# A change to a kernel

A Trainium2 kernel in raw Bass. Each change is traced through the code before it is run; then its result is given, and at the end why.

## The inputs

From the reference program:

~~~python
kernel_name = 'mk_conv_seq_d1_conv_nhwc96_fe286c'
_drawn_inputs = setup_inputs
def setup_inputs(seed: int = 0):
    np.random.seed(seed)
    _w = jnp.asarray
    def _rec_inputs():
        import jax
        import jax.numpy as jnp
        _gk = jax.random.key(seed)
        x = -9.26e-05 + 0.9999 * jax.random.normal(jax.random.fold_in(_gk, 1), (8, 512, 96, 96), jnp.float32)
        return x
    x = _rec_inputs()
    def _L0_conv_setup():
        import jax, jax.numpy as jnp
        import numpy as np
        B, C, H, W = (8, 512, 96, 96)
        CQ = C // 8
        NEG = jnp.float32(1e+30)
        ks = jax.random.split(jax.random.key(seed), 8)
        s = 0.05
        return {'x': jax.random.normal(ks[0], (B, C, H, W), jnp.float32), 'Wq': jax.random.normal(ks[1], (CQ, C), jnp.float32) * s, 'bq': jnp.zeros((CQ,), jnp.float32), 'Wk': jax.random.normal(ks[2], (CQ, C), jnp.float32) * s, 'bk': jnp.zeros((CQ,), jnp.float32), 'Wv': jax.random.normal(ks[3], (C, C), jnp.float32) * s, 'bv': jnp.zeros((C,), jnp.float32), 'gamma': jnp.full((1,), 0.1, jnp.float32)}
    _L0_conv_all = _L0_conv_setup()
    _L0_conv_in = {k: v for k, v in _L0_conv_all.items() if k in ('Wq', 'bq', 'Wk', 'bk', 'Wv', 'bv', 'gamma', )}
    del _L0_conv_all
    return {
        "x": x,
        "L0_conv_Wq": _L0_conv_in["Wq"],
        "L0_conv_bq": _L0_conv_in["bq"],
        "L0_conv_Wk": _L0_conv_in["Wk"],
        "L0_conv_bk": _L0_conv_in["bk"],
        "L0_conv_Wv": _L0_conv_in["Wv"],
        "L0_conv_bv": _L0_conv_in["bv"],
        "L0_conv_gamma": _L0_conv_in["gamma"],
    }
def setup_inputs(seed=0):
    import zlib
    import numpy as np
    out = dict(_drawn_inputs(seed))
    spreads = {'L0_conv_bq': (0.0, 0.321), 'L0_conv_bk': (0.0, 0.8), 'L0_conv_bv': (0.0, 0.8)}
    factors = {}
    for name, (base, spread) in spreads.items():
        noise = np.random.default_rng([zlib.crc32(name.encode()), seed]).standard_normal(out[name].shape)
        drawn = base * np.exp(spread * noise) if base else spread * noise
        out[name] = jnp.asarray(drawn.astype(out[name].dtype))
    for name, factor in factors.items():
        out[name] = (out[name] * factor).astype(out[name].dtype)
    return out
~~~

## The kernel

This version passes the check below. Parts that the changes do not touch are left out, as marked.

~~~python
from contextlib import ExitStack
import concourse.bass as bass
from concourse import mybir
# ... lines 4 to 9 stand in the diff
N = 96
POS = N * N
ROWS = 4
CP = ROWS * N
CHUNKS = N // ROWS
ERING = 4
PRING = 3
PIECE = 2
PIECES = N // PIECE
# ... lines 19 to 25 stand in the diff
def a_chunks(n):
    return [2 * (n - A_FIRST), 2 * (n - A_FIRST) + 1] if A_FIRST <= n <= A_LAST else []
def b_groups(n):
# ... lines 29 to 32 left out
def criss_cross_attention(nc, x, x_col, x_row, wqk_t, wv_t, bqk, bv, gamma, out):
    B = x.shape[0]
    C = wv_t.shape[0]
    CT = C // P
    CQ = wqk_t.shape[1] // 2
    assert x.shape[1] == CHUNKS and x.shape[2] == P and x.shape[3] == CT * CP and 2 * CQ == P
# ... lines 39 to 45 stand in the diff
            return (at or ctx).enter_context(nc.sbuf_tensor(name, shape, dt))
        def sem(name):
            return ctx.enter_context(nc.semaphore(name))
# ... lines 49 to 58 stand in the diff
            Sx_first = sb("Sx_first", [P, 2, CT, CP], F32R, s2)
            raw_v = sb("raw_v", [P, CT, C], F32, s2)
            raw_qk = sb("raw_qk", [P, CT, P], F32, s2)
        Y = sb("Y", [P, CHUNKS + 1, CT, CP])
        SX_SLOTS, E_SLOT, KQ_SLOT, KG_SLOT = (2, 3), 4, 5, 11
        Wv_hi = sb("Wv_hi", [P, CT, C], F32R)
        Wv_lo = sb("Wv_lo", [P, CT, C], F32R)
        Wqk_hi = sb("Wqk_hi", [P, CT, P], F32R)
        Wqk_lo = sb("Wqk_lo", [P, CT, P], F32R)
        XT_r = sb("XT_r", [P, RRING, PIECE, C])
# ... lines 69 to 88 stand in the diff
            return Sx_first if a == 0 and m % 2 else Sx
        def qk_ps(a, m):
            return bank[3] if a == 0 and m % 2 else bank[5]
        def er_ps(a, m):
# ... lines 93 to 98 stand in the diff
        wqk_in, wv_in, small_in = sem("wqk_in"), sem("wv_in"), sem("small_in")
        w_hi_made, w_lo_made, gbv_made = sem("w_hi_made"), sem("w_lo_made"), sem("gbv_made")
        ident_made, zeros_made = sem("ident_made"), sem("zeros_made")
        xt_zeroed, kg_zeroed = sem("xt_zeroed"), sem("kg_zeroed")
        xa_in = [sem(f"xa_in{j}") for j in range(2)]
        xa_first_in = [sem(f"xa_first_in{j}") for j in range(4)]
        x_hi_made, x_lo_made, x_half_used = sem("x_hi_made"), sem("x_lo_made"), sem("x_half_used")
        qk_summed, kq_evicted = sem("qk_summed"), sem("kq_evicted")
        q_gathered, k_gathered = sem("q_gathered"), sem("k_gathered")
        e_summed, e_maxed, e_shifted = sem("e_summed"), sem("e_maxed"), sem("e_shifted")
# ... lines 109 to 117 stand in the diff
        c_moved_dve, c_moved_act, r_added = sem("c_moved_dve"), sem("c_moved_act"), sem("r_added")
        y_hi_made, y_lo_made = sem("y_hi_made"), sem("y_lo_made")
        proj_summed, out_made = sem("proj_summed"), sem("out_made")
# ... lines 121 to 129 stand in the diff
            return n + START[s]
        def e_no(a, i):
            return a * (2 * CHUNKS) + i + 1
        def p_no(b, i):
            return b * (2 * CHUNKS) + i + 1
        def o_no(b, i):
            return b * (2 * N) + i + 1
        def out_landed(eng, b, n):
            eng.wait_ge(out_stored[n % 2], past(out_stored[n % 2], 16 * (b * (CHUNKS // 2) + n // 2 + 1)))
        def e_landed(eng, a, i):
            eng.wait_ge(e_stored[i % ERING], past(e_stored[i % ERING], 16 * (a * (2 * CHUNKS // ERING) + i // ERING + 1)))
# ... lines 141 to 147 left out
        def _(sp):
            for s in by_dma:
                sp.sem_inc(s, START[s])
            def load_xa(a, m):
                if m >= 2:
                    sp.wait_ge(x_lo_made, past(x_lo_made, (a * CHUNKS + m - 1) * HALVES))
                else:
                    out_landed(sp, a - 1, m)
                sp.dma_start(XA[:, m % 2, :, :].rearrange("p t n -> p (t n)"), x[a, m, :, :]).then_inc(xa_in[m % 2], 16)
            def load_xa_first(m):
                if m >= 4:
                    sp.wait_ge(x_lo_made, past(x_lo_made, (m - 3) * HALVES))
# ... lines 160 to 176 stand in the diff
                    sp.wait_ge(o_summed, past(o_summed, o_no(b, -1)))
                elif i < CRING:
                    sp.wait_ge(proj_summed, past(proj_summed, b * (CHUNKS * CT)))
                else:
                    sp.wait_ge(o_summed, past(o_summed, o_no(b, (i - CRING) * PIECE + PIECE - 1)))
                sp.dma_start(column_piece(i)[0:N, :, :], x_col[b, :, i * PIECE:(i + 1) * PIECE, :])\
                    .then_inc(xtc_in[i % CRING], 16)
            def load_xtr(b, i):
                if i < RRING:
                    sp.wait_ge(o_summed, past(o_summed, o_no(b, (PIECES - CRING + i) * PIECE + PIECE - 1)))
                else:
                    sp.wait_ge(o_summed, past(o_summed, o_no(b, N + (i - RRING) * PIECE + PIECE - 1)))
                sp.dma_start(XT_r[0:N, i % RRING, :, :], x_row[b, :, i * PIECE:(i + 1) * PIECE, :])\
                    .then_inc(xtr_in[i % RRING], 16)
            def load_xres(b, n):
                if n in (0, CHUNKS - 1):
                    sp.wait_ge(x_lo_made, past(x_lo_made, min(b + (1 if n == 0 else 2), B) * CHUNKS * HALVES))
                    out_landed(sp, b - 1 if n == 0 else b, CHUNKS - 1 if n == 0 else 0)
                else:
                    sp.wait_ge(y_lo_made, past(y_lo_made, (b * CHUNKS + n) * HALVES))
                sp.dma_start(Y[:, out_slot(n), :, :].rearrange("p t n -> p (t n)"), x[b, n, :, :])\
                    .then_inc(xres_in[n % 2], 16)
            def store_out(b, n):
                sp.wait_ge(out_made, past(out_made, (b * CHUNKS + n + 1) * CT))
# ... lines 201 to 220 left out
            def row_stage(b, more):
# ... lines 222 to 226 left out
                for n in range(CHUNKS):
                    a_now = a_chunks(n) if more else []
                    b_now = b_groups(n) if more else []
# ... lines 230 to 281 left out
            def last(b):
# ... lines 283 to 285 left out
            for j in range(2):
                sp.wait_ge(out_stored[j], past(out_stored[j], 16 * (CHUNKS // 2) * B))
        @block.gpsimd
        def _(pool):
            for s in by_pool:
                pool.sem_inc(s, START[s])
            def gather_k(a, g):
                if g == 0:
                    pool.wait_ge(kq_evicted, past(kq_evicted, (a + 1) * CHUNKS))
                    pool.wait_ge(kg_zeroed, a + 1)
                pool.wait_ge(e_summed, past(e_summed, e_no(a, CHUNKS + g - 2)))
# ... lines 297 to 299 left out
            def zero_kg(a, before=True):
                if before:
                    out_landed(pool, a - 1, KG_SLOT)
                    pool.wait_ge(p_scaled, past(p_scaled, p_no(a - 1, CHUNKS + B_FIRST + 3)))
                nc.gpsimd.memset(Kg[CQ:P, :, :], 0.0).then_inc(kg_zeroed, 1)
# ... lines 305 to 321 stand in the diff
            def column_stage(b):
                for i in range(PRING):
                    scale(b, i)
                zero_xt(b)
                for g in range(CHUNKS):
                    scale(b, g + PRING)
            def row_stage(b, more):
                scale(b, CHUNKS + 3)
                for n in range(CHUNKS):
                    b_now = b_groups(n) if more else []
# ... lines 332 to 345 left out
            def prologue():
                nc.gpsimd.memset(ident[:, :], 0.0).then_inc(ident_made, 1)
                pool.wait_ge(ident_made, 1)
                nc.gpsimd.affine_select(out=ident[:, :], in_=ident[:, :], compare_op=ALU.not_equal, fill=1.0,
                                        base=0, pattern=[[-1, N]], channel_multiplier=1).then_inc(ident_made, 1)
# ... lines 351 to 366 left out
            def last(b):
# ... lines 368 to 371 left out
        def _(act):
            for s in by_act:
                act.sem_inc(s, START[s])
            def round_x(a, m):
# ... lines 376 to 382 left out
                for h, cts in enumerate(halves):
                    if h == 0:
                        act.wait_ge(x_half_used, past(x_half_used, a * CHUNKS + m + 1 - turns(a)))
                    else:
                        act.wait_ge(qk_summed, past(qk_summed, a * CHUNKS + m + 1 - turns(a)))
                    nc.scalar.activation(sx(a, m)[:, 0, cts, :], xa(a, m)[:, cts, :], ACT.Copy).then_inc(x_hi_made, 1)
            def evict_kq(a, m, before=True):
                ps = qk_ps(a, m)
                act.wait_ge(qk_summed, past(qk_summed, a * CHUNKS + m + 1))
                act.wait_ge(e_summed, past(e_summed, e_no(a, m - 2)))
                if m % 4 == 0 and before:
                    out_landed(act, a - 1, KQ_SLOT + m // 4)
                nc.scalar.activation(KQ[:, m * CP:(m + 1) * CP], ps[:, 0:CP], ACT.Identity, bias=bqk_sb[:, :])
                nc.scalar.activation(Q[0:CQ, m % 2, :], ps[CQ:P, 0:CP], ACT.Identity, bias=bqk_sb[CQ:P, :])\
# ... lines 397 to 403 stand in the diff
                    act.wait_ge(kq_evicted, past(kq_evicted, (a + 1) * CHUNKS))
                act.wait_ge(e_summed, past(e_summed, e_no(a, CHUNKS + g - 2)))
# ... lines 406 to 423 stand in the diff
                if n == 0:
# ... lines 425 to 435 stand in the diff
                for i in range(ERING):
# ... lines 437 to 449 stand in the diff
                    if a_now:
                        evict_kq(b + 1, a_now[0])
                        round_x(b + 1, a_now[1])
                        exponentials(b + 1, a_now[0])
                        evict_kq(b + 1, a_now[1])
                    if more and n + 1 == A_FIRST:
# ... lines 456 to 458 left out
                    if b_now and b_now[0] == 0:
                        gather_q(b + 1, 0)
                        gather_q(b + 1, 1)
                    for g in b_now[:3]:
                        if g + 2 < CHUNKS:
                            gather_q(b + 1, g + 2)
# ... lines 465 to 472 stand in the diff
                        if g + 2 < CHUNKS:
# ... lines 474 to 479 stand in the diff
                nc.scalar.activation(Wqk_hi[:, :, :], raw_qk[:, :, :], ACT.Copy).then_inc(w_hi_made, 1)
                round_x(0, 0)
                round_x(0, 1)
                act.wait_ge(small_in, 48)
                for m in range(CHUNKS):
                    evict_kq(0, m, before=False)
# ... lines 486 to 491 left out
                gather_q(0, 1)
                for g in range(CHUNKS):
# ... lines 494 to 499 stand in the diff
                row_stage(b, True)
            def last(b):
                column_stage(b)
                row_stage(b, False)
            batches(act, prologue, whole, last)
        @block.vector
        def _(dve):
            for s in by_dve:
                dve.sem_inc(s, START[s])
            def low_x(a, m):
                for h, cts in enumerate(halves):
                    dve.wait_ge(x_hi_made, past(x_hi_made, (a * CHUNKS + m) * HALVES + h + 1))
                    nc.vector.tensor_tensor(sx(a, m)[:, 1, cts, :], xa(a, m)[:, cts, :],
                                            sx(a, m)[:, 0, cts, :].bitcast(F32), ALU.subtract).then_inc(x_lo_made, 1)
            def low_y(b, n, h):
                dve.wait_ge(y_hi_made, past(y_hi_made, (b * CHUNKS + n) * HALVES + h + 1))
                nc.vector.tensor_tensor(Sy[:, 1, halves[h], :], Y[:, n + 1, halves[h], :],
                                        Sy[:, 0, halves[h], :].bitcast(F32), ALU.subtract).then_inc(y_lo_made, 1)
            def shift(a, i, before=True):
# ... lines 519 to 532 stand in the diff
                if along:
# ... lines 534 to 578 stand in the diff
                at = Y[:, n + 1, :, r * N:(r + 1) * N]
                nc.vector.tensor_tensor(at, or_ps[i % RBANKS][:, 0:CT * N].rearrange("p (t n) -> p t n", t=CT), at,
                                        ALU.add).then_inc(r_added, 1)
            def finish(b, n, c):
                dve.wait_ge(proj_summed, past(proj_summed, (b * CHUNKS + n) * CT + c + 1))
                if c == 0:
                    j = n % 2
                    dve.wait_ge(xres_in[j], past(xres_in[j], 16 * (b * (CHUNKS // 2) + n // 2 + 1)))
                at = Y[:, out_slot(n), c, :]
# ... lines 588 to 604 stand in the diff
                low_y(b, 0, 1)
                add_row(b, 1, 2)
                add_row(b, 1, 3)
                for n in range(CHUNKS):
# ... lines 609 to 614 stand in the diff
                    if b_now and b_now[0]:
                        sum_z(b + 1, CHUNKS + b_now[0] - 1)
                    if a_now:
                        low_x(b + 1, a_now[1])
                        shift(b + 1, a_now[0])
                    if b_now:
# ... lines 621 to 635 stand in the diff
                            low_x(b + 1, a_now[1] + 1)
                        shift(b + 1, a_now[1])
                    if b_now:
# ... lines 639 to 645 stand in the diff
                    if n + 2 < CHUNKS:
                        add_row(b, n + 2, 0)
                    if n + 1 < CHUNKS:
# ... lines 649 to 655 stand in the diff
                        add_row(b, n + 2, 2)
                        add_row(b, n + 2, 3)
                    if a_now:
                        sum_z(b + 1, a_now[1])
                    for g in b_now[4:]:
                        shift(b + 1, CHUNKS + g)
                        sum_z(b + 1, CHUNKS + g - 1)
            def prologue():
                dve.wait_ge(w_hi_made, 1)
                nc.vector.tensor_tensor(Wqk_lo[:, :, :], raw_qk[:, :, :], Wqk_hi[:, :, :].bitcast(F32),
                                        ALU.subtract).then_inc(w_lo_made, 1)
# ... lines 667 to 678 left out
                nc.vector.tensor_tensor(Wv_lo[:, :, :], raw_v[:, :, :], Wv_hi[:, :, :].bitcast(F32), ALU.subtract)\
                    .then_inc(w_lo_made, 1)
                dve.wait_ge(small_in, 48)
                nc.vector.tensor_scalar(bv_sb[:, :], bv_sb[:, :], gamma_sb[:, 0:1], None, ALU.mult)\
# ... lines 683 to 695 stand in the diff
            def last(b):
                column_stage(b)
                row_stage(b, False)
            batches(dve, prologue, whole, last)
        @block.tensor
        def _(pe):
            for s in by_pe:
                pe.sem_inc(s, START[s])
            def project_kq(a, m):
                ps = qk_ps(a, m)
                pe.wait_ge(kq_evicted, past(kq_evicted, a * CHUNKS + m + 1 - turns(a)))
                if m == 0:
                    pe.wait_ge(f_made, past(f_made, a * 2))
                for ct in range(CT):
                    if ct % (CT // HALVES) == 0:
                        pe.wait_ge(x_lo_made, past(x_lo_made, (a * CHUNKS + m) * HALVES + ct // (CT // HALVES) + 1))
                    for n, (w, lo) in enumerate(((Wqk_hi, 0), (Wqk_hi, 1), (Wqk_lo, 0))):
                        last = nc.tensor.matmul(ps[:, 0:CP], w[:, ct, :], sx(a, m)[:, lo, ct, :],
                                                start=(ct == 0 and n == 0), stop=(ct == CT - 1 and n == 2))
                    if ct == CT // HALVES - 1:
                        last.then_inc(x_half_used, 1)
                last.then_inc(qk_summed, 1)
            def row_energies(a, m):
                pe.wait_ge(kq_evicted, past(kq_evicted, a * CHUNKS + m + 1))
                pe.wait_ge(e_shifted, past(e_shifted, e_no(a, m - turns(a))))
                for r in range(ROWS):
                    last = nc.tensor.matmul(er_ps(a, m)[0:N, r * N:(r + 1) * N], Q[:, m % 2, r * N:(r + 1) * N],
                                            KQ[:, m * CP + r * N:m * CP + (r + 1) * N], start=True, stop=True)
                last.then_inc(e_summed, 1)
            def column_energies(a, g):
                pe.wait_ge(q_gathered, past(q_gathered, a * CHUNKS + g + 1))
                pe.wait_ge(k_gathered, past(k_gathered, a * CHUNKS + g + 1))
                pe.wait_ge(e_shifted, past(e_shifted, e_no(a, CHUNKS + g - 2)))
                for r in range(ROWS):
                    last = nc.tensor.matmul(ec_ps[g % 2][0:N, r * N:(r + 1) * N], Q[:, g % 2, r * N:(r + 1) * N],
                                            Kg[:, g % 2, r * N:(r + 1) * N], start=True, stop=True)
# ... lines 732 to 754 stand in the diff
                moved = c_moved_act if r % 2 else c_moved_dve
                pe.wait_ge(moved, past(moved, b * (N // 2) + (i - CBANKS) // 2 + 1))
                for ct in range(CT):
                    last = nc.tensor.matmul(oc_ps[i % CBANKS][:, ct * N:(ct + 1) * N],
                                            column_piece(j)[:, u, ct * P:(ct + 1) * P], Pt[:, g % 2, r * N:(r + 1) * N],
                                            start=True, stop=True)
                last.then_inc(o_summed, 1)
            def attend_row(b, n, r):
# ... lines 763 to 775 stand in the diff
                    last = nc.tensor.matmul(or_ps[i % RBANKS][:, ct * N:(ct + 1) * N],
                                            XT_r[:, j % RRING, u, ct * P:(ct + 1) * P],
                                            Pt[:, n % 2, r * N:(r + 1) * N], start=True, stop=True)
                last.then_inc(o_summed, 1)
            def project(b, n, c):
                pe.wait_ge(out_made, past(out_made, (b * CHUNKS + n) * CT + c - 1))
                at = slice(c * P, (c + 1) * P)
                for ct in range(CT):
                    if c == 0 and ct % (CT // HALVES) == 0:
                        pe.wait_ge(y_lo_made, past(y_lo_made, (b * CHUNKS + n) * HALVES + ct // (CT // HALVES) + 1))
                    for k, (w, lo) in enumerate(((Wv_hi, 0), (Wv_hi, 1), (Wv_lo, 0))):
                        last = nc.tensor.matmul(proj_ps[c % 2][:, 0:CP], w[:, ct, at], Sy[:, lo, ct, :],
# ... lines 788 to 805 stand in the diff
                    a_now = a_chunks(n) if more else []
                    b_now = b_groups(n) if more else []
                    turn_now = more and n == CHUNKS - 1
                    if a_now:
                        project_kq(b + 1, a_now[0])
                    project(b, n, 0)
                    if a_now:
# ... lines 813 to 819 stand in the diff
                        project_kq(b + 1, a_now[1])
                    if b_now:
                        column_energies(b + 1, b_now[1])
                    project(b, n, 2)
                    if a_now:
                        row_energies(b + 1, a_now[1])
# ... lines 826 to 835 stand in the diff
                    if b_now:
                        column_energies(b + 1, b_now[3])
# ... lines 838 to 842 left out
            def prologue():
# ... lines 844 to 850 left out
                for g in range(CHUNKS):
                    column_energies(0, g)
# ... lines 853 to 859 stand in the diff
            def last(b):
                column_stage(b)
                row_stage(b, False)
            batches(pe, prologue, whole, last)
def kernel(**inputs):
# ... lines 865 to 869 left out
    B, C, H, W = x.shape
# ... lines 871 to 888 left out
~~~

## The check

Each version is built for the chip and then run in the instruction-level simulator with its race detector on. The run must end, and the outputs must be finite and agree with the reference within bounds. A version can fail by a data race, a semaphore race, a deadlock, NaN or inf, wrong values, a read of memory that it has not written, or a refusal by the build. The simulator fills memory that was never written with NaN and refuses most reads of bytes that still belong to an earlier tile.

## Change 1, to the kernel above

~~~diff
--- before.py
+++ after.py
@@ -4,6 +4,7 @@
 ALU = mybir.AluOpType
 ACT = mybir.ActivationFunctionType
 AX_X = mybir.AxisListType.X
+AX_XY = mybir.AxisListType.XY
 F32 = mybir.dt.float32
 F32R = mybir.dt.float32r
 P = 128
@@ -19,7 +20,9 @@
 CRING = 6
 RRING = 3
 CBANKS = 4
-RBANKS = 3
+RBANKS = 4
+BLOCK = 32
+BLOCKS = N // BLOCK
 A_FIRST, A_LAST = 6, 17
 B_FIRST, B_LAST = 18, 22
 B_EACH = 5
@@ -39,7 +42,7 @@
     HALVES = 2
     halves = [slice(h * CT // HALVES, (h + 1) * CT // HALVES) for h in range(HALVES)]
     SLOT = CT * CP
-    e_dram = nc.dram_tensor("e_scratch", (2, B, N, N, N), F32, kind="Internal").ap()
+    e_dram = nc.dram_tensor("e_scratch", (2, B, CHUNKS, BLOCKS, N, ROWS * BLOCK), F32, kind="Internal").ap()
     ctx = ExitStack()
     with ctx:
         def sb(name, shape, dt=F32, at=None):
@@ -49,10 +52,12 @@
         with ExitStack() as s1:
             XA = sb("XA", [P, 2, CT, CP], F32, s1)
             Sx = sb("Sx", [P, 2, CT, CP], F32R, s1)
-            E = sb("E", [P, ERING, ROWS, N], F32, s1)
+            E = sb("E", [P, ERING, CP], F32, s1)
             KQ = sb("KQ", [P, POS], F32, s1)
             Kg = sb("Kg", [P, 2, CP], F32, s1)
             st = sb("st", [P, 4, N], F32, s1)
+            mx_c = sb("mx_c", [P, N], F32, s1)
+            zs_c = sb("zs_c", [P, N], F32, s1)
         with ExitStack() as s2:
             sb("below_first", [P, 12, CT, CP], F32, s2)
             XA_first = sb("XA_first", [P, 2, CT, CP], F32, s2)
@@ -69,20 +74,21 @@
         with ExitStack() as s3:
             XT_c = sb("XT_c", [P, CRING - RRING, PIECE, C], F32, s3)
         Sy = sb("Sy", [P, 2, CT, CP], F32R)
-        Pe = sb("Pe", [N, PRING, ROWS, N])
+        Pe = sb("Pe", [N, PRING, CP])
         Pt = sb("Pt", [P, 2, CP])
         Q = sb("Q", [P, 2, CP])
-        mx = sb("mx", [N, 2, N])
-        zs = sb("zs", [N, 2, N])
-        F = sb("F", [N, 2, N])
+        with ExitStack() as s4:
+            mx_r = sb("mx_r", [N, N], F32, s4)
+            zs_r = sb("zs_r", [N, N], F32, s4)
+        F = sb("F", [N, 2, BLOCKS, N])
         ident = sb("ident", [N, N])
         bqk_sb = sb("bqk_sb", [P, 1])
         gamma_sb = sb("gamma_sb", [P, 1])
         bv_sb = sb("bv_sb", [P, CT])
         bank = [ctx.enter_context(nc.psum_tensor(f"bank{i}", [P, 512], F32)) for i in range(8)]
-        oc_ps, or_ps, proj_ps = (*bank[0:3], bank[5]), bank[0:RBANKS], bank[3:5]
-        ec_ps, t_ps = bank[5:7], bank[7]
-        st_ps, f_ps = bank[5], bank[6]
+        oc_ps, or_ps, proj_ps = (*bank[0:3], bank[5]), (bank[7], *bank[0:3]), bank[3:5]
+        ec_ps, st_ps = bank[5:7], bank[7][0:N, 0:2 * N].rearrange("p (k n) -> p k n", k=2)
+        f_ps = (bank[6][0:N, 0:BLOCKS * N], bank[7][0:N, 2 * N:(2 + BLOCKS) * N])
         def xa(a, m):
             return XA_first[:, m % 4 - 2, :, :] if a == 0 and m % 4 >= 2 else XA[:, m % 2, :, :]
         def sx(a, m):
@@ -93,6 +99,16 @@
             return bank[4] if a == 0 and m % 2 else bank[6]
         def turns(a):
             return 2 if a == 0 else 1
+        def mx(along):
+            return mx_r[:, :] if along else mx_c[0:N, :]
+        def zs(along):
+            return zs_r[:, :] if along else zs_c[0:N, :]
+        def by_row(at):
+            return at.rearrange("p (b r f) -> p r b f", b=BLOCKS, r=ROWS)
+        def by_block(at):
+            return at.rearrange("p (b r f) -> p b r f", b=BLOCKS, r=ROWS)
+        def per_block(at):
+            return at.rearrange("k (p q) -> k q p", q=BLOCKS).unsqueeze(2).to_broadcast((N, BLOCKS, BLOCKS, BLOCK))
         def column_piece(i):
             j = i % CRING
             return XT_r[:, j, :, :] if j < RRING else XT_c[:, j - RRING, :, :]
@@ -109,9 +125,9 @@
         e_exped, c_masked, z_summed = sem("e_exped"), sem("c_masked"), sem("z_summed")
         e_stored = [sem(f"e_stored{j}") for j in range(ERING)]
         st_turned, st_step, st_exped = sem("st_turned"), sem("st_step"), sem("st_exped")
-        f_turned, f_made = sem("f_turned"), sem("f_made")
+        f_chooser, f_ready, f_turned, f_made = sem("f_chooser"), sem("f_ready"), sem("f_turned"), sem("f_made")
         p_in = [sem(f"p_in{j}") for j in range(PRING)]
-        p_scaled, p_turned, pt_made = sem("p_scaled"), sem("p_turned"), sem("pt_made")
+        p_scaled, p_turned = sem("p_scaled"), sem("p_turned")
         xtc_in = [sem(f"xtc_in{j}") for j in range(CRING)]
         xtr_in = [sem(f"xtr_in{j}") for j in range(RRING)]
         o_summed = sem("o_summed")
@@ -121,9 +137,9 @@
         xres_in = [sem(f"xres_in{j}") for j in range(2)]
         out_stored = [sem(f"out_stored{j}") for j in range(2)]
         by_dma = (*xa_in, *xa_first_in, *e_stored, *p_in, *xtc_in, *xtr_in, *xres_in, *out_stored)
-        by_pe = (x_half_used, qk_summed, e_summed, p_turned, o_summed, proj_summed)
-        by_act = (x_hi_made, kq_evicted, q_gathered, e_exped, pt_made, c_moved_act, y_hi_made)
-        by_dve = (x_lo_made, e_maxed, e_shifted, z_summed, c_moved_dve, r_added, y_lo_made, out_made, f_made)
+        by_pe = (x_half_used, qk_summed, e_summed, o_summed, proj_summed)
+        by_act = (x_hi_made, kq_evicted, q_gathered, e_exped, c_moved_act, y_hi_made)
+        by_dve = (x_lo_made, e_maxed, e_shifted, z_summed, p_turned, c_moved_dve, r_added, y_lo_made, out_made, f_made)
         by_pool = (k_gathered, c_masked, p_scaled)
         START = {**{s: 16 for s in by_dma}, **{s: 8 for s in (*by_pe, *by_act, *by_dve, *by_pool)}}
         def past(s, n):
@@ -160,17 +176,20 @@
                 sp.dma_start(xa(0, m).rearrange("p t n -> p (t n)"), x[0, m, :, :]).then_inc(xa_first_in[m % 4], 16)
             def store_row_energies(a, m):
                 sp.wait_ge(e_exped, past(e_exped, e_no(a, m)))
-                sp.dma_start(e_dram[1, a, :, m * ROWS:(m + 1) * ROWS, :], E[0:N, m % ERING, :, :])\
+                sp.dma_start(e_dram[1, a, m, :, :, :].rearrange("b i x -> i b x"),
+                             E[0:N, m % ERING, :].rearrange("p (b x) -> p b x", b=BLOCKS))\
                     .then_inc(e_stored[m % ERING], 16)
             def store_column_energies(a, g):
                 sp.wait_ge(c_masked, past(c_masked, a * CHUNKS + g + 1))
-                sp.dma_start(e_dram[0, a, :, g * ROWS:(g + 1) * ROWS, :], E[0:N, g % ERING, :, :])\
+                sp.dma_start(e_dram[0, a, g, :, :, :].rearrange("b i x -> i b x"),
+                             E[0:N, g % ERING, :].rearrange("p (b x) -> p b x", b=BLOCKS))\
                     .then_inc(e_stored[g % ERING], 16)
             def load_p(b, i):
                 along, n = i // CHUNKS, i % CHUNKS
                 sp.wait_ge(p_turned, past(p_turned, p_no(b, i - PRING)))
                 e_landed(sp, b, n if along else CHUNKS + n)
-                sp.dma_start(Pe[:, i % PRING, :, :], e_dram[along, b, :, n * ROWS:(n + 1) * ROWS, :])\
+                sp.dma_start(Pe[:, i % PRING, :],
+                             e_dram[along, b, n, :, :, :].rearrange("b (p q) x -> (b p) (q x)", q=BLOCKS))\
                     .then_inc(p_in[i % PRING], 16)
             def load_xtc(b, i):
                 if i < RRING:
@@ -305,17 +324,18 @@
                 pool.wait_ge(kg_zeroed, a + 1)
             def mask(a, g):
                 pool.wait_ge(e_exped, past(e_exped, e_no(a, CHUNKS + g)))
-                at = E[0:N, g % ERING, :, :]
+                at = by_block(E[0:N, g % ERING, :])
                 nc.gpsimd.affine_select(out=at, in_=at, compare_op=ALU.not_equal, fill=0.0, base=0,
-                                        pattern=[[0, ROWS], [-1, N]], channel_multiplier=1).then_inc(c_masked, 1)
+                                        pattern=[[-BLOCK, BLOCKS], [0, ROWS], [-1, BLOCK]], channel_multiplier=1)\
+                    .then_inc(c_masked, 1)
             def scale(b, i):
                 along, n = i // CHUNKS, i % CHUNKS
                 if n == 0:
                     pool.wait_ge(f_made, past(f_made, b * 2 + along + 1))
                 pool.wait_ge(p_in[i % PRING], past(p_in[i % PRING], 16 * (b * (2 * CHUNKS // PRING) + i // PRING + 1)))
-                f = F[:, along, n * ROWS:(n + 1) * ROWS].unsqueeze(2).to_broadcast((N, ROWS, N))
-                nc.gpsimd.tensor_tensor(Pe[:, i % PRING, :, :], Pe[:, i % PRING, :, :], f, ALU.mult)\
-                    .then_inc(p_scaled, 1)
+                f = F[:, along, :, n * ROWS:(n + 1) * ROWS].unsqueeze(3).to_broadcast((N, BLOCKS, ROWS, BLOCK))
+                at = by_block(Pe[:, i % PRING, :])
+                nc.gpsimd.tensor_tensor(at, at, f, ALU.mult).then_inc(p_scaled, 1)
             def zero_xt(b):
                 pool.wait_ge(proj_summed, past(proj_summed, b * (CHUNKS * CT)))
                 nc.gpsimd.memset(XT_c[N:P, :, :, :], 0.0).then_inc(xt_zeroed, 1)
@@ -397,7 +417,7 @@
                     .then_inc(kq_evicted, 1)
             def exponentials(a, i):
                 act.wait_ge(e_shifted, past(e_shifted, e_no(a, i)))
-                at = E[0:N, i % ERING, :, :]
+                at = E[0:N, i % ERING, :]
                 nc.scalar.activation(at, at, ACT.Exp).then_inc(e_exped, 1)
             def gather_q(a, g):
                 if g == 0:
@@ -406,18 +426,11 @@
                 src = KQ[CQ:P, :].rearrange("p (h w) -> p w h", w=N)[:, g * ROWS:(g + 1) * ROWS, :]
                 nc.scalar.activation(Q[0:CQ, g % 2, :].rearrange("p (w h) -> p w h", w=ROWS), src, ACT.Copy)\
                     .then_inc(q_gathered, 1)
-            def copy_turned(b, i):
-                act.wait_ge(p_turned, past(p_turned, p_no(b, i)))
-                act.wait_ge(o_summed, past(o_summed, o_no(b, (i - 2) * ROWS + ROWS - 1)))
-                nc.scalar.activation(Pt[0:N, i % 2, :], t_ps[0:N, 0:CP], ACT.Copy).then_inc(pt_made, 1)
             def move_column(b, i):
                 act.wait_ge(o_summed, past(o_summed, o_no(b, i)))
                 to = Y[:, 1:, :, :].rearrange("p n t (r w) -> p t n r w", w=N)[:, :, :, :, i]
-                for t in range(CT):
-                    last = nc.scalar.activation(
-                        to[:, t, :, :], oc_ps[i % CBANKS][:, t * N:(t + 1) * N].rearrange("p (n r) -> p n r", r=ROWS),
-                        ACT.Copy)
-                last.then_inc(c_moved_act, 1)
+                nc.scalar.activation(to, oc_ps[i % CBANKS][:, 0:CT * N].rearrange("p (t n r) -> p t n r", t=CT, r=ROWS),
+                                     ACT.Copy).then_inc(c_moved_act, 1)
             def round_y(b, n):
                 act.wait_ge(r_added, past(r_added, b * N + (n + 1) * ROWS))
                 act.wait_ge(proj_summed, past(proj_summed, (b * CHUNKS + n) * CT))
@@ -425,11 +438,14 @@
                     act.wait_ge(o_summed, past(o_summed, o_no(b, N - 1)))
                 for cts in halves:
                     nc.scalar.activation(Sy[:, 0, cts, :], Y[:, n + 1, cts, :], ACT.Copy).then_inc(y_hi_made, 1)
+            def choose_factors(a):
+                act.wait_ge(e_summed, past(e_summed, e_no(a, 2 * CHUNKS - 1)))
+                nc.scalar.activation(Kg[0:N, 0, 0:BLOCKS * N].rearrange("k (q b p) -> k q b p", q=BLOCKS, b=BLOCKS),
+                                     per_block(ident[:, :]), ACT.Copy).then_inc(f_chooser, 1)
             def factors(a):
-                act.wait_ge(st_step, a * 8 + 3)
+                act.wait_ge(st_step, a * 7 + 3)
                 nc.scalar.activation(st[0:N, 1:3, :], st[0:N, 1:3, :], ACT.Exp).then_inc(st_exped, 1)
             def column_stage(b):
-                copy_turned(b, 0)
                 for j in range(2):
                     out_landed(act, b - 1, CHUNKS - 3 + j)
                 act.wait_ge(y_lo_made, past(y_lo_made, b * CHUNKS * HALVES))
@@ -437,13 +453,10 @@
                     e_landed(act, b, 2 * CHUNKS - ERING + i)
                 act.wait_ge(f_made, past(f_made, b * 2 + 2))
                 for g in range(CHUNKS):
-                    copy_turned(b, g + 1)
                     move_column(b, g * ROWS + 1)
                     move_column(b, g * ROWS + 3)
             def row_stage(b, more):
-                copy_turned(b, CHUNKS + 1)
                 round_y(b, 0)
-                copy_turned(b, CHUNKS + 2)
                 for n in range(CHUNKS):
                     a_now = a_chunks(n) if more else []
                     b_now = b_groups(n) if more else []
@@ -465,8 +478,6 @@
                         exponentials(b + 1, CHUNKS + g)
                     if n + 1 < CHUNKS:
                         round_y(b, n + 1)
-                    if n + 3 < CHUNKS:
-                        copy_turned(b, CHUNKS + n + 3)
                     if a_now:
                         exponentials(b + 1, a_now[1])
                     for g in b_now[3:]:
@@ -474,6 +485,7 @@
                             gather_q(b + 1, g + 2)
                         exponentials(b + 1, CHUNKS + g)
                 if more:
+                    choose_factors(b + 1)
                     factors(b + 1)
             def prologue():
                 act.wait_ge(wqk_in, 16)
@@ -494,6 +506,8 @@
                     if g + 2 < CHUNKS:
                         gather_q(0, g + 2)
                     exponentials(0, CHUNKS + g)
+                act.wait_ge(ident_made, 2)
+                choose_factors(0)
                 factors(0)
             def whole(b):
                 column_stage(b)
@@ -519,14 +533,17 @@
                 along, n = 1 - i // CHUNKS, i % CHUNKS
                 src = er_ps(a, n) if along else ec_ps[n % 2]
                 ps = src[0:N, 0:CP].rearrange("p (r n) -> p r n", r=ROWS)
-                m = mx[:, along, n * ROWS:(n + 1) * ROWS]
+                m = mx(along)[:, n * ROWS:(n + 1) * ROWS]
                 dve.wait_ge(e_summed, past(e_summed, e_no(a, i)))
+                if i == CHUNKS and before:
+                    out_landed(dve, a - 1, KG_SLOT)
                 nc.vector.tensor_reduce(m, ps, AX_X, ALU.max).then_inc(e_maxed, 1)
                 if i == 0 and before:
                     out_landed(dve, a - 1, E_SLOT)
                 e_landed(dve, a, i - ERING)
                 dve.wait_ge(e_maxed, past(e_maxed, e_no(a, i)))
-                nc.vector.tensor_tensor(E[0:N, i % ERING, :, :], ps, m.unsqueeze(2).to_broadcast((N, ROWS, N)),
+                nc.vector.tensor_tensor(by_row(E[0:N, i % ERING, :]), ps.rearrange("p r (b f) -> p r b f", b=BLOCKS),
+                                        m.unsqueeze(2).unsqueeze(3).to_broadcast((N, ROWS, BLOCKS, BLOCK)),
                                         ALU.subtract).then_inc(e_shifted, 1)
             def sum_z(a, i):
                 along, n = 1 - i // CHUNKS, i % CHUNKS
@@ -534,45 +551,48 @@
                     dve.wait_ge(e_exped, past(e_exped, e_no(a, i)))
                 else:
                     dve.wait_ge(c_masked, past(c_masked, a * CHUNKS + n + 1))
-                nc.vector.tensor_reduce(zs[:, along, n * ROWS:(n + 1) * ROWS], E[0:N, i % ERING, :, :], AX_X, ALU.add)\
+                nc.vector.tensor_reduce(zs(along)[:, n * ROWS:(n + 1) * ROWS], by_row(E[0:N, i % ERING, :]), AX_XY, ALU.add)\
                     .then_inc(z_summed, 1)
             def factors(a, before=True):
-                turned = st_ps[0:N, 0:2 * N].rearrange("p (k n) -> p k n", k=2)
                 dve.wait_ge(st_turned, a + 1)
+                dve.wait_ge(e_maxed, past(e_maxed, e_no(a, 2 * CHUNKS - 1)))
                 if before:
                     out_landed(dve, a - 1, KG_SLOT)
-                nc.vector.tensor_tensor(st[0:N, 0, :], turned[:, 0, :], mx[:, 0, :], ALU.max).then_inc(st_step, 1)
-                dve.wait_ge(st_step, a * 8 + 1)
-                nc.vector.tensor_tensor(st[0:N, 1, :], mx[:, 0, :], st[0:N, 0, :], ALU.subtract).then_inc(st_step, 1)
-                nc.vector.tensor_tensor(st[0:N, 2, :], turned[:, 0, :], st[0:N, 0, :], ALU.subtract)\
-                    .then_inc(st_step, 1)
-            def factors_of_columns(a):
-                turned = st_ps[0:N, 0:2 * N].rearrange("p (k n) -> p k n", k=2)
-                steps = a * 8
+                nc.vector.tensor_tensor(st[0:N, 0, :], st_ps[:, 0, :], mx(0), ALU.max).then_inc(st_step, 1)
+                dve.wait_ge(st_step, a * 7 + 1)
+                nc.vector.tensor_tensor(st[0:N, 1, :], mx(0), st[0:N, 0, :], ALU.subtract).then_inc(st_step, 1)
+                nc.vector.tensor_tensor(st[0:N, 2, :], st_ps[:, 0, :], st[0:N, 0, :], ALU.subtract).then_inc(st_step, 1)
+            def factors_ready(a):
+                steps = a * 7
+                dve.wait_ge(st_exped, a + 1)
+                nc.vector.tensor_tensor(st[0:N, 3, :], st_ps[:, 1, :], st[0:N, 2, :], ALU.mult).then_inc(st_step, 1)
                 dve.wait_ge(z_summed, past(z_summed, e_no(a, 2 * CHUNKS - 1)))
-                dve.wait_ge(st_exped, a + 1)
-                nc.vector.tensor_tensor(st[0:N, 3, :], turned[:, 1, :], st[0:N, 2, :], ALU.mult).then_inc(st_step, 1)
-                nc.vector.tensor_tensor(st[0:N, 0, :], st[0:N, 1, :], zs[:, 0, :], ALU.mult).then_inc(st_step, 1)
+                nc.vector.tensor_tensor(st[0:N, 0, :], st[0:N, 1, :], zs(0), ALU.mult).then_inc(st_step, 1)
                 dve.wait_ge(st_step, steps + 5)
                 nc.vector.tensor_tensor(st[0:N, 0, :], st[0:N, 0, :], st[0:N, 3, :], ALU.add).then_inc(st_step, 1)
-                nc.vector.tensor_scalar(st[0:N, 1:3, :], st[0:N, 1:3, :], gamma_sb[0:N, 0:1], None, ALU.mult)\
-                    .then_inc(st_step, 1)
+                nc.vector.tensor_scalar(st[0:N, 1:3, :], st[0:N, 1:3, :], gamma_sb[0:N, 0:1], None, ALU.mult)
+                dve.wait_ge(st_step, steps + 6)
+                nc.vector.reciprocal(st[0:N, 3, :], st[0:N, 0, :]).then_inc(st_step, 1)
                 dve.wait_ge(st_step, steps + 7)
-                nc.vector.reciprocal(st[0:N, 3, :], st[0:N, 0, :]).then_inc(st_step, 1)
-                dve.wait_ge(st_step, steps + 8)
+                nc.vector.tensor_tensor(st[0:N, 1, :], st[0:N, 1, :], st[0:N, 3, :], ALU.mult).then_inc(f_ready, 1)
+                nc.vector.tensor_tensor(
+                    Kg[0:N, 1, 0:BLOCKS * N].rearrange("k (q b p) -> k q b p", q=BLOCKS, b=BLOCKS),
+                    per_block(st[0:N, 2, :]), per_block(st[0:N, 3, :]), ALU.mult).then_inc(f_ready, 1)
+            def take_factors(a, along):
+                dve.wait_ge(f_turned, a * 2 + along + 1)
                 dve.wait_ge(p_scaled, past(p_scaled, p_no(a, -1)))
-                nc.vector.tensor_tensor(F[:, 0, :], st[0:N, 1, :], st[0:N, 3, :], ALU.mult).then_inc(f_made, 1)
-                nc.vector.tensor_tensor(st[0:N, 0, :], st[0:N, 2, :], st[0:N, 3, :], ALU.mult).then_inc(f_turned, 1)
-            def factors_of_rows(a):
-                dve.wait_ge(f_turned, a * 2 + 2)
-                nc.vector.tensor_copy(F[:, 1, :], f_ps[0:N, 0:N]).then_inc(f_made, 1)
+                nc.vector.tensor_copy(F[:, along, :, :], f_ps[along].rearrange("p (q n) -> p q n", q=BLOCKS))\
+                    .then_inc(f_made, 1)
+            def turn(b, i):
+                dve.wait_ge(p_scaled, past(p_scaled, p_no(b, i)))
+                dve.wait_ge(o_summed, past(o_summed, o_no(b, (i - 2) * ROWS + ROWS - 1)))
+                nc.vector.transpose(Pt[0:N, i % 2, :].rearrange("j (r p q) -> j q r p", r=ROWS, q=BLOCKS),
+                                    by_block(Pe[:, i % PRING, :])).then_inc(p_turned, 1)
             def move_column(b, i):
                 dve.wait_ge(o_summed, past(o_summed, o_no(b, i)))
                 to = Y[:, 1:, :, :].rearrange("p n t (r w) -> p t n r w", w=N)[:, :, :, :, i]
-                for t in range(CT):
-                    last = nc.vector.tensor_copy(
-                        to[:, t, :, :], oc_ps[i % CBANKS][:, t * N:(t + 1) * N].rearrange("p (n r) -> p n r", r=ROWS))
-                last.then_inc(c_moved_dve, 1)
+                nc.vector.tensor_copy(to, oc_ps[i % CBANKS][:, 0:CT * N].rearrange("p (t n r) -> p t n r", t=CT, r=ROWS))\
+                    .then_inc(c_moved_dve, 1)
             def add_row(b, n, r):
                 i = n * ROWS + r
                 dve.wait_ge(o_summed, past(o_summed, o_no(b, N + i)))
@@ -588,17 +608,22 @@
                 nc.vector.scalar_tensor_tensor(at, proj_ps[c % 2][:, 0:CP], bv_sb[:, c:c + 1], at,
                                                op0=ALU.add, op1=ALU.add).then_inc(out_made, 1)
             def column_stage(b):
+                turn(b, 0)
+                take_factors(b, 1)
                 for j in range(2):
                     out_landed(dve, b - 1, CHUNKS - 3 + j)
                 for i in range(ERING):
                     e_landed(dve, b, 2 * CHUNKS - ERING + i)
                 for g in range(CHUNKS):
+                    turn(b, g + 1)
                     move_column(b, g * ROWS)
                     move_column(b, g * ROWS + 2)
             def row_stage(b, more):
+                turn(b, CHUNKS + 1)
                 dve.wait_ge(c_moved_act, past(c_moved_act, (b + 1) * (N // 2)))
                 for r in range(ROWS):
                     add_row(b, 0, r)
+                turn(b, CHUNKS + 2)
                 add_row(b, 1, 0)
                 low_y(b, 0, 0)
                 add_row(b, 1, 1)
@@ -609,6 +634,10 @@
                     a_now = a_chunks(n) if more else []
                     b_now = b_groups(n) if more else []
                     turn_now = more and n == CHUNKS - 1
+                    if turn_now:
+                        shift(b + 1, 2 * CHUNKS - 1)
+                        sum_z(b + 1, 2 * CHUNKS - 2)
+                        factors(b + 1)
                     finish(b, n, 0)
                     if more and n + 1 == A_FIRST:
                         low_x(b + 1, 0)
@@ -621,15 +650,15 @@
                         shift(b + 1, CHUNKS + b_now[0])
                     if turn_now:
                         sum_z(b + 1, 2 * CHUNKS - 1)
-                        factors(b + 1)
+                        factors_ready(b + 1)
                     finish(b, n, 1)
                     if b_now:
                         shift(b + 1, CHUNKS + b_now[1])
                         sum_z(b + 1, CHUNKS + b_now[0])
-                    if turn_now:
-                        factors_of_columns(b + 1)
                     if a_now:
                         sum_z(b + 1, a_now[0])
+                    if n + 3 < CHUNKS:
+                        turn(b, CHUNKS + n + 3)
                     finish(b, n, 2)
                     if a_now:
                         if a_now[1] + 1 < CHUNKS:
@@ -639,7 +668,7 @@
                         shift(b + 1, CHUNKS + b_now[2])
                         sum_z(b + 1, CHUNKS + b_now[1])
                     if turn_now:
-                        factors_of_rows(b + 1)
+                        take_factors(b + 1, 0)
                     finish(b, n, 3)
                     if n + 1 < CHUNKS:
                         low_y(b, n + 1, 0)
@@ -649,7 +678,7 @@
                         low_y(b, n + 1, 1)
                     if n + 2 < CHUNKS:
                         add_row(b, n + 2, 1)
-                    if b_now:
+                    if b_now and CHUNKS - 1 not in b_now:
                         shift(b + 1, CHUNKS + b_now[3])
                         sum_z(b + 1, CHUNKS + b_now[2])
                     if n + 2 < CHUNKS:
@@ -683,13 +712,13 @@
                     .then_inc(gbv_made, 1)
                 dve.wait_ge(gbv_made, 1)
                 for g in range(CHUNKS):
-                    shift(0, CHUNKS + g)
+                    shift(0, CHUNKS + g, before=False)
                     if g:
                         sum_z(0, CHUNKS + g - 1)
                 sum_z(0, 2 * CHUNKS - 1)
                 factors(0, before=False)
-                factors_of_columns(0)
-                factors_of_rows(0)
+                factors_ready(0)
+                take_factors(0, 0)
             def whole(b):
                 column_stage(b)
                 row_stage(b, True)
@@ -732,23 +761,22 @@
                 last.then_inc(e_summed, 1)
             def turn_stats(a):
                 pe.wait_ge(z_summed, past(z_summed, e_no(a, CHUNKS - 1)))
-                pe.wait_ge(e_shifted, past(e_shifted, e_no(a, 2 * CHUNKS - 1)))
-                nc.tensor.transpose(st_ps[0:N, 0:N], mx[:, 1, :], ident[:, :])
-                nc.tensor.transpose(st_ps[0:N, N:2 * N], zs[:, 1, :], ident[:, :]).then_inc(st_turned, 1)
-            def turn_factors(a):
-                pe.wait_ge(f_turned, a * 2 + 1)
-                nc.tensor.transpose(f_ps[0:N, 0:N], st[0:N, 0, :], ident[:, :]).then_inc(f_turned, 1)
-            def turn(b, i):
-                pe.wait_ge(p_scaled, past(p_scaled, p_no(b, i)))
-                pe.wait_ge(pt_made, past(pt_made, p_no(b, i - 1)))
-                for r in range(ROWS):
-                    last = nc.tensor.transpose(t_ps[0:N, r * N:(r + 1) * N], Pe[:, i % PRING, r, :], ident[:, :])
-                last.then_inc(p_turned, 1)
+                pe.wait_ge(r_added, past(r_added, a * N))
+                nc.tensor.transpose(st_ps[:, 0, :], mx(1), ident[:, :])
+                nc.tensor.transpose(st_ps[:, 1, :], zs(1), ident[:, :]).then_inc(st_turned, 1)
+            def turn_factors(a, along):
+                pe.wait_ge(f_ready, a * 2 + along + 1)
+                if not along:
+                    pe.wait_ge(f_chooser, a + 1)
+                for q in range(BLOCKS):
+                    last = nc.tensor.matmul(f_ps[along][:, q * N:(q + 1) * N], Kg[0:N, along, q * N:(q + 1) * N],
+                                            ident[:, :] if along else st[0:N, 1, :], start=True, stop=True)
+                last.then_inc(f_turned, 1)
             def attend_column(b, g, r):
                 i = g * ROWS + r
                 j, u = i // PIECE, i % PIECE
                 if r == 0:
-                    pe.wait_ge(pt_made, past(pt_made, p_no(b, g)))
+                    pe.wait_ge(p_turned, past(p_turned, p_no(b, g)))
                 if u == 0:
                     pe.wait_ge(xtc_in[j % CRING],
                                past(xtc_in[j % CRING], 16 * (b * (PIECES // CRING) + j // CRING + 1)))
@@ -763,13 +791,15 @@
                 i = n * ROWS + r
                 j, u = i // PIECE, i % PIECE
                 if r == 0:
-                    pe.wait_ge(pt_made, past(pt_made, p_no(b, CHUNKS + n)))
+                    pe.wait_ge(p_turned, past(p_turned, p_no(b, CHUNKS + n)))
                 if u == 0:
                     pe.wait_ge(xtr_in[j % RRING],
                                past(xtr_in[j % RRING], 16 * (b * (PIECES // RRING) + j // RRING + 1)))
-                if i < RBANKS:
-                    pe.wait_ge(c_moved_act, past(c_moved_act, (b + 1) * (N // 2)))
-                    pe.wait_ge(c_moved_dve, past(c_moved_dve, (b + 1) * (N // 2)))
+                if i == 0:
+                    pe.wait_ge(f_made, past(f_made, b * 2 + 2))
+                elif i < RBANKS:
+                    moved = c_moved_dve if i % 2 else c_moved_act
+                    pe.wait_ge(moved, past(moved, (b + 1) * (N // 2) - (RBANKS - 1 - i) // 2 - (1 - i % 2)))
                 else:
                     pe.wait_ge(r_added, past(r_added, b * N + i - RBANKS + 1))
                 for ct in range(CT):
@@ -788,18 +818,14 @@
                                                 start=(ct == 0 and k == 0), stop=(ct == CT - 1 and k == 2))
                 last.then_inc(proj_summed, 1)
             def column_stage(b):
-                turn(b, 0)
                 pe.wait_ge(r_added, past(r_added, b * N))
-                pe.wait_ge(f_made, past(f_made, b * 2 + 2))
                 for g in range(CHUNKS):
-                    turn(b, g + 1)
                     for r in range(ROWS):
                         if g * ROWS + r == RRING * PIECE:
                             pe.wait_ge(xt_zeroed, b + 1)
                         attend_column(b, g, r)
             def row_stage(b, more):
                 for n in range(2):
-                    turn(b, CHUNKS + n + 1)
                     for r in range(ROWS):
                         attend_row(b, n, r)
                 for n in range(CHUNKS):
@@ -813,7 +839,7 @@
                         row_energies(b + 1, a_now[0])
                     if b_now:
                         column_energies(b + 1, b_now[0])
-                    if turn_now:
+                    if more and n == CHUNKS - 2:
                         turn_stats(b + 1)
                     project(b, n, 1)
                     if a_now:
@@ -826,10 +852,10 @@
                     if b_now:
                         column_energies(b + 1, b_now[2])
                     if turn_now:
-                        turn_factors(b + 1)
+                        turn_factors(b + 1, 0)
                     project(b, n, 3)
-                    if n + 3 < CHUNKS:
-                        turn(b, CHUNKS + n + 3)
+                    if turn_now:
+                        turn_factors(b + 1, 1)
                     if n + 2 < CHUNKS:
                         attend_row(b, n + 2, 0)
                         attend_row(b, n + 2, 1)
@@ -853,7 +879,8 @@
                 pe.wait_ge(w_lo_made, 2)
                 pe.wait_ge(ident_made, 2)
                 turn_stats(0)
-                turn_factors(0)
+                turn_factors(0, 0)
+                turn_factors(0, 1)
             def whole(b):
                 column_stage(b)
                 row_stage(b, True)
~~~

### Trace

1. The diff, in order.
- Constants: `AX_XY`, `RBANKS` 3→4, `BLOCK`=32, `BLOCKS`=3.
- `e_scratch` becomes (2,B,24,3,96,128).
- `E` and `Pe` become flat. `mx`/`zs` split into `mx_c`/`zs_c` (in s1, over Y) and `mx_r`/`zs_r` (in s4, under `F`). `F` grows to [N,2,3,N].
- Banks: `or_ps`=(7,0,1,2). `st_ps` is bank 7 columns 0:192. `f_ps` is bank 6 0:288 and bank 7 192:480. `t_ps` goes.
- Semaphores: `f_chooser` and `f_ready` are new, `pt_made` goes, `p_turned` moves to DVE.
- Energy DMAs, mask and scale are re-indexed. The PE transpose plus ACT copy becomes a DVE `turn`. Both `move_column` are merged. The factor chain is rewritten (7 steps). The placement of turns, stats and the last shift changes, as do the waits of `attend_row`.

2. Does the block transpose yield the right layout? `E` is stored (b r f), and DRAM holds [b,i,(r f)]. `load_p` reads "b (p q) x -> (b p) (q x)": partition 32b+p, free q·128+r·32+f holds E[i=3p+q, r, j=32b+f]. The Trainium skill's VectorE page says DVE transposes 32×32 blocks independently. Block (q,r) puts f on the partition and p on the column, and the output view `j q r p` addresses r·96+3p+q. So Pt[j,r,i]=E[i,r,j]. 96 partitions and innermost 32 are whole blocks, with three free dims per side.

3. Do the factors match it? Chooser[k,q,b,p]=ident[k,3p+q], so the matmul gives F[32b+p,0,q,w]=st1[3p+q,w], the column factor at h=i. For rows, lhsT=factor[h,3p+q] against ident gives F[32b+p,1,q,h]. `scale` broadcasts (b→q, r, f→0), where the view's first dim is q in `Pe`. That matches. The mask gives i−32b−f, zero on the diagonal. `AX_XY` sums b and f, leaving [N,4].

4. Space and aliases. s1: XA, Sx, E and KQ fill slots 0 to 10. Slot 11 has 768+384+192=1344 of 1536 floats. The lower area was 192·3=576 floats and is now `F`=576, with `mx_r`/`zs_r` (192) beneath it, so there is no growth.

5. Does `mx_r` damage `F[:,0]`? Batch b+1's row shifts start near n=6. `scale(b,23)`, the last reader of `F[:,0]`, came before `turn(b,23)`, which waits `p_scaled` on the same DVE queue. `F[:,1]` starts at float 288, beyond 192. In the other direction, `take_factors(.,0)` waits `f_turned`, later on PE than the transposes that read `mx_r` and `zs_r`. Closed.

6. Does `mx_c` in slot 11 hit an output or a later Y? `shift` at i==24 waits `out_landed(dve, a - 1, KG_SLOT)` before its reduce. Afterwards ACT's `move_column` follows `f_made` 2b+2. DVE makes that increment in `take_factors(b,1)`, after `f_turned`; this also covers PE's reads of `Kg` and `st`. DVE's own moves come later in its queue. Batch 0 uses `before=False` in the column loop.

7. `Kg` reuse: `choose_factors` waits `e_summed` for 47. DVE's slot 1 write follows shift(47), which waits the same count. `ident` is covered by `ident_made` 2 in batch 0. PE waits `f_ready` 2a+1 plus `f_chooser` a+1, then 2a+2.

8. Step counts: `factors` raises 1,2,3. Then st3 raises 4, st0 5, the add 6 and the reciprocal 7, so a batch adds 7 and `a * 7` agrees. The gamma scaling carries no increment; is its result visible? The reciprocal after it raises 7, and the wait on 7 stands before st1 is read. The Trainium skill's PSUM page calls the VectorE queue strict FIFO, and an intervening DVE op plus this wait lies between them. `tensor_scalar` writes st1 and st2 after the wait for 5, so the products have read them.

9. Banks. Bank 7: `turn_stats` waits `r_added` (b+1)·96. add_row(23,3) is in DVE's n=21, before PE's turn_stats at n=22 can block it. DVE reads `st_ps[:,1]` before `f_ready` 2, so the `f_ps[1]` writes do not overlap it. `attend_row` 0 then waits `f_made` 2b+2. Bank 6: `f_ready` follows shift(47), its last reader.
Row i=1 takes bank 0, last column 92, DVE's 47th move: 48−1−0=47. i=2 takes bank 1, column 93, ACT's 47th: 48−0−1=47. i=3 takes bank 2, column 94, DVE's 48th: 48. i=4 waits `r_added` 1. Column 95 in bank 5, read by ACT: DVE waits full `c_moved_act` before add_row(0,0), so PE inherits it at i=4, long before `project_kq`.
Column attend 3 writes bank 5: attend 0 waited `p_turned` from turn(b,0), after shift(46) on DVE.

10. `Pt` writer and reader: turn(b,0) waits `o_summed` 192b−4, chunk 46's last read. PE waits `p_turned` at r==0. `Pe` reload waits `p_turned(i-3)`. Initialisation of Pt's upper rows lies in left-out lines.

11. Deadlock in columns: turn(g+1) waits sums through 4g−1. Those PE instructions need moves through 4g−5, done in trip g−1. At g=23, turn(24) needs `scale(b,24)` and `f_made` 2b+2, which DVE gave at the stage's start. Rows: turn(27+n) waits sums of row n+1, issued in PE trip n−1. PE needs turn(26+n) in trip n, and DVE did it in trip n−1; turn(26) is before the loop. Scale(27) also precedes pool's loop. The SP load order is left out.

12. The end of the batch: groups at n=22 are 20..23. shift(47) and sum_z(46) move to n=23's start, straight after low_y(23), with nothing new before them. ACT's exp(47) stands after round_y(23), which low_y needs, so there is no cycle. `factors` waits `st_turned` from PE's n=22, whose inputs (row z, `r_added`) date from n≤21. sum_z(47) follows finish(23,0), and `factors_ready` needs only ACT's exp, which follows `choose_factors` (PE's n=22).

13. Operands: the merged moves have free dims 4,24,4. Tensor_tensor operands have three free dims. Pool touches SBUF only. The `Kg` and `st` inputs start in quadrant 0. Matmul outputs are 96 columns inside one bank, each complete with start=True.

14. Forecast: no fault appears in the printed lines. The riskiest new access is `mx_r` and `zs_r` overwriting the bytes of `F[:,0]`, closed by `turn`'s `dve.wait_ge(p_scaled, ...)`. What remains uncertain is the strided DVE transpose and the unseen SP order. A pass is expected.

Verdict before the run: it passes the check (chance of passing: 80 in 100).

### Result

The version failed with a data race.

~~~text
RaceCondition: Single-core race (core 0)
READ(Y) without proper synchronization with prior op WRITE(Y) which is DVE instruction #280, but this READ is only synchronized with DVE instructions through #279.
Prior Instruction I-11582 : DVE TensorCopy wait:S[o_summed]>=101 out=[dt.float32@Y_set+1628:[[38400, 128], [384, 4], [1536, 24], [96, 4]]] in=[dt.float32@bank0_set:[[512, 128], [1, 384]]]  update:S[c_moved_dve]++1
Current Instruction I-11590 : DVE TensorTensor wait:S[o_summed]>=105 out=[dt.float32@Y_set+1536:[[38400, 128], [384, 4], [1, 96]]] in=[dt.float32@bank7_set:[[512, 128], [1, 384]], dt.float32@Y_set+1536:[[38400, 128], [384, 4], [1, 96]]] op=AluOpType.add  update:S[r_added]++1
~~~

## Trying a fix

The prior write is DVE's `move_column(0, 92)`: its wait is 8+92+1=101, and its output starts at 1536+92=1628. The current instruction is `add_row(0, 0, 0)`, wait 8+96+1=105, which reads every column of that row. It inherits DVE ordering only through PE's `attend_row(0, 0, 0)`. There the change replaced both full move waits by `f_made`; the `p_turned` wait reaches `turn(0, 24)`, queued just before the move of column 92, hence the message's #279. Step 9 counted bank reuse, but not this same-engine read after write. Row 1 inherits only 47 DVE moves and row 2 no more, so their adds lack column 94 too. The repair must supply all 48 moves to DVE itself before the first add. One wait beside the full `c_moved_act` wait does so for every row and leaves PE's staggered bank waits intact.

~~~diff
--- before.py
+++ after.py
@@ -622,4 +622,5 @@
                 turn(b, CHUNKS + 1)
                 dve.wait_ge(c_moved_act, past(c_moved_act, (b + 1) * (N // 2)))
+                dve.wait_ge(c_moved_dve, past(c_moved_dve, (b + 1) * (N // 2)))
                 for r in range(ROWS):
                     add_row(b, 0, r)
~~~

A batch makes 48 DVE moves, one increment each, all queued before this wait, so it can be met and orders columns 92 and 94 before every `add_row`. The next increment belongs to the next batch, after the wait. No space or semaphore is added, and no cycle, since the moves need only column sums. A second fault could still lie behind this one, in the factor chain, the strided transpose or left-out lines; the printed counts there agree. Chance of passing: 84 in 100.

The patched version passed the check.

The run confirms that DVE's wait for all 48 moves removes the reported race and exposes nothing behind it; the patched version was not run on a chip. It cures the fault, and every printed hunk of change 1 stays. It gives up only DVE starting row 0's adds before its last moves complete. The forecast's "the moves need only column sums" holds for `move_column`'s own wait; in the queue each also stands behind `turn`, which waits `p_scaled`. The try's "only through PE's `attend_row(0, 0, 0)`" is too strong: DVE's full `c_moved_act` wait also brings DVE ordering, by way of ACT and the column sums, but that reaches only 46 DVE moves, through column 90.

## Why change 1 failed

Order between a write and a later read on one DVE queue has to come from a completion wait or an explicit drain. The message shows that the order is required, and the Trainium skill's VectorE page agrees that the DRAIN after every DVE op does not make a same-engine read-after-write safe. Before the change, PE's full `c_moved_dve` wait supplied it, and DVE inherited that through `o_summed`. That page also measured that one intervening DVE op removes the stale read. Here move 94 and turn(b, 25) intervene, so harm on a chip is unclear (not run).

The trace in hindsight. Step 9 missed it. It treated the new `attend_row` waits as guards of PSUM banks only: 47, 47 and 48 moves for i=1, 2 and 3. That arithmetic is right, but the removed `pe.wait_ge(c_moved_dve, past(c_moved_dve, (b + 1) * (N // 2)))` also guarded Y. The step noted that DVE waits for the full `c_moved_act`, and never asked for the same from `c_moved_dve`.

The printed code shows the gap: `add_row` reads `at` in Y, and in `column_stage` `turn(b, g + 1)` stands before both moves of its trip. Step 10 looked at `Pt` and step 11 at cycles, neither at Y. Step 11 also has a harmless slip: column 4g−5 is moved in trip g−2, not g−1, so its conclusion stands. Step 14's claim that no fault appears in the printed lines was false, and its riskiest access, `F[:,0]`, was not the one that failed. The patched version passed with that access unchanged.

To carry over. When a change narrows or removes a wait on another engine, list every buffer it ordered, including a read and write on one VectorE queue that relied on it through a second engine's semaphore.
